# A change to a kernel

A Trainium2 kernel in raw Bass. Each change is traced through the code before it is run; then its result is given, and at the end why.

## The inputs

The reference program's inputs, by name, type and shape:

~~~text
x: float32 [1250, 1024]
src: int32 [20000]
dst: int32 [20000]
L0_gnn_rms_w: float32 [1024]
L0_gnn_W_down: float32 [1024, 256]
L0_gnn_Wl: float32 [256, 256]
L0_gnn_Wr: float32 [256, 256]
L0_gnn_att: float32 [4, 64]
L0_gnn_W_up: float32 [256, 1024]
L0_ffn_w_gate: float32 [352, 1024]
L0_ffn_w_up: float32 [352, 1024]
L0_ffn_w_down: float32 [1024, 352]
~~~

## The kernel

This version passes the check below. Parts that the changes do not touch are left out, as marked.

~~~python
from contextlib import ExitStack
import concourse.bass as bass
from concourse import mybir
N, IN, HID, H, D = 1250, 1024, 256, 4, 64
E, INTER, FP4 = 20000, 352, 16
P = 128
NB = 10
BN = N // NB
TILES = -(-E // P)
STEPS = TILES + NB - 1
PAIRS = STEPS // 2
PADDED = STEPS + 4
KC = IN // P
CH = 2 * BN
CHUNKS = N // CH
PARTS = 3
W2 = 2 * HID
GU = 2 * INTER
NQ = IN // FP4
NQH = INTER // FP4
EXT = 2 * H + 1
BIG = 1e30
FAR = 5000.0
RING = 4
SPLIT = 112
QCOLS = (P, P, INTER - 2 * P)
MAGIC = 1.5 * 2.0 ** 22
class Chain:
    def __init__(self, engine, semaphore):
        self.engine, self.semaphore, self.base, self.k = engine, semaphore, 0, 0
    def link(self, instruction):
        instruction.then_inc(self.semaphore, 1)
        self.k += 1
        self.engine.wait_ge(self.semaphore, self.base + self.k)
    def enter(self, index, each):
        self.before, self.each = self.base + self.k, each
        self.base, self.k = self.before + index * each, 0
    def leave(self, times):
        assert self.k == self.each, self.k
        self.base, self.k = self.before + times * self.each, 0
def gnn_ffn(nc, x, xT, src, dst, rms, w_down, w_lr, att, w_up, f_gu, f_down, out, xl_table, gu_table, dn_table):
    fp32, bf16, i32 = mybir.dt.float32, mybir.dt.bfloat16, mybir.dt.int32
    ALU, ACT, AX = mybir.AluOpType, mybir.ActivationFunctionType, mybir.AxisListType
    ctx = ExitStack()
    with ctx:
        def sb(name, shape, dt=fp32):
            return ctx.enter_context(nc.sbuf_tensor(name, shape, dt))
        def sem(name):
            return ctx.enter_context(nc.semaphore(name))
# ... lines 50 to 52 left out
            def __init__(self, at=0):
                self.at = at
            def take(self, *shape, parts=P):
                size = 1
                for n in shape:
                    size *= n
                view = arena[0:parts, self.at:self.at + size]
                self.at += size
                assert self.at <= STEPS * HID
                if len(shape) == 1:
                    return view
                names = "abcd"[:len(shape)]
                return view.rearrange(f"p ({' '.join(names)}) -> p {' '.join(names)}",
                                      **{c: n for c, n in zip(names[1:], shape[1:])})
# ... lines 67 to 83 left out
        q_out = c0.take(IN)
        q_turned = c0.take(KC, P)
        c1 = Cursor()
        gu_sb = c1.take(KC, GU)
        dn_sb = c1.take(3, IN)
        wu_sb = c1.take(2, IN)
        x1 = c1.take(NB, IN, parts=BN)
        attended = c1.take(HID, parts=BN)
        attendedT = c1.take(2, BN)
        f_y = c1.take(IN, parts=BN)
        f_v = c1.take(IN, parts=BN)
        f_w = c1.take(IN, parts=BN)
        f_m = c1.take(IN, parts=BN)
        f_q = c1.take(IN, parts=BN)
        xqT = c1.take(KC, BN)
        h_e = c1.take(INTER, parts=BN)
        h_s = c1.take(INTER, parts=BN)
        h_y = c1.take(INTER, parts=BN)
        h_v = c1.take(INTER, parts=BN)
        h_w = c1.take(INTER, parts=BN)
        h_m = c1.take(INTER, parts=BN)
        h_q = c1.take(INTER, parts=BN)
        hqT = c1.take(3, BN)
        f_out = c1.take(IN, parts=BN)
        merged = c1.take(NB, HID, parts=BN)
        xl_back = c1.take(NB, HID, parts=BN)
        xr_all = sb("xr_all", [P, NB * PARTS * HID // 2])
        xr_parts = xr_all[0:BN, :].bitcast(bf16).rearrange("p (b a f) -> p b a f", b=NB, a=PARTS)
        self_parts = sb("self_parts", [BN, NB, PARTS, H], bf16)
# ... lines 113 to 136 left out
        q_max = sb("q_max", [P, NQ])
        q_scale = sb("q_scale", [P, NQ])
        stats = sb("stats", [BN, 2, 6])
        mean_var = sb("mean_var", [BN, NB, 2])
        mv = sb("mv", [BN, 2])
        wait_taker = sb("wait_taker", [BN, 3])
        r_a = sb("r_a", [BN, NB])
        r_y = sb("r_y", [BN, NB])
        r_t = sb("r_t", [BN, NB])
        r_half = sb("r_half", [BN, NB])
        neg_mean = sb("neg_mean", [BN, NB])
        extras = xr_all[:, 0:STEPS * EXT].rearrange("p (s e) -> p s e", e=EXT)
        seg_last = sb("seg_last", [PAIRS, 256])
        node_ext = sb("node_ext", [BN, NB, EXT])
        psum = ctx.enter_context(nc.psum_tensor("psum", [P, 8, 512], fp32))
        bank = [psum[:, n, :] for n in range(8)]
# ... lines 153 to 183 left out
            sem(n) for n in ("edges_in", "params_in", "xT_in", "x_in", "lr_in", "att_in"))
        edges_blank, iotas_done, ones_done, idents_done = (
            sem(n) for n in ("edges_blank", "iotas_done", "ones_done", "idents_done"))
        dve_own, act_own, pool_own = sem("dve_own"), sem("act_own"), sem("pool_own")
        passed_ready, tile_no_ready, chosen_ready, step_edges_ready, tables_ready = (
            sem(n) for n in ("passed_ready", "tile_no_ready", "chosen_ready", "step_edges_ready", "tables_ready"))
        wd_ready, c_ready, c_copied, cw_ready, cw_copied = (
# ... lines 191 to 195 left out
        wq_in, wq_ready, wq_turned, wq_copied, wq_stored = (
            sem(n) for n in ("wq_in", "wq_ready", "wq_turned", "wq_copied", "wq_stored"))
        q_exact_in, q_exact = sem("q_exact_in"), sem("q_exact")
# ... lines 199 to 203 left out
        scores_ready, pairs_ready, pairs_copied, ends_ready, ends_turned, runs_ready, runs_turned, max_ready, max_turned = (
            sem(n) for n in ("scores_ready", "pairs_ready", "pairs_copied", "ends_ready", "ends_turned",
                             "runs_ready", "runs_turned", "max_ready", "max_turned"))
        shifted, exp_in, exp_done, sums_open, weighted_ready, step_summed = (
            sem(n) for n in ("shifted", "exp_in", "exp_done", "sums_open", "weighted_ready", "step_summed"))
        merged_ready, zeros_done = sem("merged_ready"), sem("zeros_done")
        weights_back, x_back = sem("weights_back"), sem("x_back")
        attended_ready, attended_turned, attended_copied, up_ready, x1_ready = (
            sem(n) for n in ("attended_ready", "attended_turned", "attended_copied", "up_ready", "x1_ready"))
        f_var_ready, f_power_ready, norm_in, normed, xq_ready, xq_turned, xq_copied = (
            sem(n) for n in ("f_var_ready", "f_power_ready", "norm_in", "normed", "xq_ready", "xq_turned", "xq_copied"))
        gu_ready, rounding_in, h_read, hq_ready, hq_turned, hq_copied, down_ready, out_ready, out_stored = (
            sem(n) for n in ("gu_ready", "rounding_in", "h_read", "hq_ready", "hq_turned", "hq_copied", "down_ready",
                             "out_ready", "out_stored"))
        block = ctx.enter_context(nc.Block())
        FP4_TILES = 6
        DN_TILES = 4
        def gu_rows(t):
            return P if t < 5 else GU - 5 * P
        WQ_STORES = FP4_TILES + 2 * DN_TILES
# ... lines 224 to 235 left out
        def _(sp):
            sp.wait_ge(edges_blank, 1)
            for t, edges in enumerate((src, dst)):
                full = E // P - P
                sp.dma_start(edge_i[:, t, 0, :], edges[0:P * P].rearrange("(p e) -> p e", p=P)).then_inc(edges_in, 16)
                sp.dma_start(edge_i[0:full, t, 1, :],
                             edges[P * P:(P + full) * P].rearrange("(p e) -> p e", p=full)).then_inc(edges_in, 16)
                sp.dma_start(edge_i[full:full + 1, t, 1, 0:E % P],
                             edges[(P + full) * P:E].rearrange("(p e) -> p e", p=1)).then_inc(edges_in, 16)
            sp.dma_start(wd_sb, w_down.rearrange("(c p) f -> p c f", p=P)).then_inc(params_in, 16)
            sp.dma_start(rms_sb[:, :], rms).then_inc(params_in, 16)
            sp.dma_start(xT_sb, xT.rearrange("(c p) n -> p c n", p=P)).then_inc(xT_in, 16)
            sp.dma_start(wlr_sb, w_lr.rearrange("(c p) f -> p c f", p=P)).then_inc(lr_in, 16)
            xv = x.rearrange("(b p) f -> p b f", p=BN)
            sp.dma_start(x_rows[0:SPLIT], xv[0:SPLIT]).then_inc(x_in, 16)
            sp.dma_start(x_rows[SPLIT:BN], xv[SPLIT:BN]).then_inc(x_in, 16)
            sp.dma_start(att_row[:, :], att.partition_broadcast(P)).then_inc(att_in, 16)
            dn_v = f_down.rearrange("(t j p) i -> t p j i", j=2, p=P)
            gu_t = gu_table.rearrange("(c p) n -> p c n", p=P)
            for t in range(FP4_TILES + DN_TILES):
                if t:
                    sp.wait_ge(q_exact_in, t)
                if t < FP4_TILES:
                    n = gu_rows(t)
                    sp.dma_start(q_in[0:n], f_gu[t * P:t * P + n, :]).then_inc(wq_in, 16)
                else:
                    sp.dma_start(q_in[:, 0:2 * INTER].rearrange("p (j i) -> p j i", j=2),
                                 dn_v[t - FP4_TILES]).then_inc(wq_in, 16)
                if t:
                    store_quantised(sp, t - 1, gu_t)
            store_quantised(sp, FP4_TILES + DN_TILES - 1, gu_t)
            sp.wait_ge(lr_scaled, 2 * NB)
            tv = xl_table.rearrange("(b p) f -> p b f", p=BN)
            sp.dma_start(tv[0:SPLIT], xl_sb[0:SPLIT, :, :]).then_inc(xl_stored, 16)
            sp.dma_start(tv[SPLIT:BN], xl_sb[SPLIT:BN, :, :]).then_inc(xl_stored, 16)
            sp.wait_ge(step_summed, PAIRS)
            sp.wait_ge(weighted_ready, PAIRS)
            sp.dma_start(xl_back[0:SPLIT], tv[0:SPLIT]).then_inc(xl_in, 16)
            sp.dma_start(xl_back[SPLIT:BN], tv[SPLIT:BN]).then_inc(xl_in, 16)
            sp.wait_ge(wq_stored, 16 * WQ_STORES)
            sp.dma_start(wu_sb, w_up.rearrange("(c p) f -> p c f", p=P)).then_inc(weights_back, 16)
            sp.dma_start(gu_sb, gu_table.rearrange("(c p) n -> p c n", p=P)).then_inc(weights_back, 16)
            sp.dma_start(dn_sb[:, 0:2, :], dn_table[0:2 * P].rearrange("(c p) n -> p c n", p=P)).then_inc(weights_back, 16)
            sp.dma_start(dn_sb[0:QCOLS[2], 2, :], dn_table[2 * P:INTER]).then_inc(weights_back, 16)
            sp.dma_start(x1[0:SPLIT], xv[0:SPLIT]).then_inc(x_back, 16)
            sp.dma_start(x1[SPLIT:BN], xv[SPLIT:BN]).then_inc(x_back, 16)
            with sp.Fori(0, NB) as b:
                sp.wait_ge(out_ready, b + 2)
                sp.dma_start(out[bass.ds(b * BN, SPLIT), :], f_out[0:SPLIT]).then_inc(out_stored, 16)
                sp.dma_start(out[bass.ds(b * BN + SPLIT, BN - SPLIT), :], f_out[SPLIT:BN]).then_inc(out_stored, 16)
            sp.wait_ge(out_stored, 32 * NB)
        @block.gpsimd
        def _(pool):
            nc.gpsimd.iota(count_i[:, :], pattern=[[1, STEPS]], base=0, channel_multiplier=0).then_inc(iotas_done, 1)
            nc.gpsimd.iota(part_i[:, :], pattern=[[P, 2]], base=0, channel_multiplier=1).then_inc(iotas_done, 1)
            nc.gpsimd.iota(slide_i[:, :], pattern=[[1, P + 3]], base=-1, channel_multiplier=-1).then_inc(iotas_done, 1)
            pool.wait_ge(var_ready, 2)
            nc.gpsimd.tensor_tensor(r_y[:, :], r_a[:, :], r_half[:, :], ALU.pow).then_inc(power_ready, 1)
            pool.wait_ge(xl_stored, 32)
            pool.wait_ge(tables_ready, 1)
            pool.wait_ge(split_done, CHUNKS)
            pool.wait_ge(wq_stored, 16 * WQ_STORES)
            for s in range(STEPS):
                if s >= RING:
                    pool.wait_ge(gathered_in[s % RING], 16 * (s // RING))
                nc.gpsimd.indirect_dma_start(
                    out=gathered[:, s, :], out_offset=None, in_=xl_table[:, :],
                    in_offset=bass.IndirectOffsetOnAxis(ap=idx[:, s:s + 1], axis=0),
                ).then_inc(gathered_in[s % RING], 16)
            with pool.Fori(0, NB) as b:
                pool.wait_ge(f_var_ready, b + 1)
                nc.gpsimd.tensor_tensor(r_y[:, 0:1], r_a[:, 0:1], r_half[:, 0:1], ALU.pow).then_inc(f_power_ready, 1)
        @block.scalar
        def _(act):
            def exact_below(v, w, t):
                act.wait_ge(q_exact_in, t)
                nc.scalar.activation(w, v, ACT.Copy, scale=1.0 - 2.0 ** -24).then_inc(q_exact, 1)
            def turned_out(t):
# ... lines 314 to 376 left out
            for n in range(3):
# ... lines 378 to 381 left out
                else:
                    nc.scalar.activation(seg_pair, bank[2][0:PAIRS, 0:2 * P], ACT.Copy).then_inc(pairs_copied, 1)
            act.wait_ge(exp_in, 1)
            nc.scalar.activation(extras[:, :, 0:H], score[:, :, :], ACT.Exp).then_inc(exp_done, 1)
            nc.scalar.activation(extras[:, :, H:2 * H], dst_self[:, :, :], ACT.Exp, scale=-1.0).then_inc(exp_done, 1)
            with act.Fori(0, NB) as b:
                act.wait_ge(attended_turned, b + 1)
                nc.scalar.activation(attendedT, bank[0][:, 0:2 * BN].rearrange("p (c n) -> p c n", c=2),
                                     ACT.Copy).then_inc(attended_copied, 1)
                act.wait_ge(norm_in, b + 1)
                nc.scalar.activation(f_y, x1[:, bass.ds(b, 1), :].rearrange("p a f -> p (a f)"), ACT.Identity,
                                     bias=r_t[:, 1:2], scale=r_y[:, 1:2]).then_inc(normed, 1)
                act.wait_ge(rounding_in, 2 * b + 1)
                nc.scalar.activation(f_w, f_v, ACT.Copy, scale=1.0 - 2.0 ** -24).then_inc(q_exact, 1)
                for half in range(2):
                    act.wait_ge(xq_turned, 2 * b + half + 1)
                    nc.scalar.activation(xqT[:, 4 * half:4 * half + 4, :],
                                         bank[1 + half][:, 0:4 * BN].rearrange("p (c n) -> p c n", c=4),
                                         ACT.Copy).then_inc(xq_copied, 1)
                act.wait_ge(gu_ready, b + 1)
                nc.scalar.activation(h_e, bank[5][0:BN, 0:INTER], ACT.Exp, scale=-1.0).then_inc(h_read, 1)
                act.wait_ge(rounding_in, 2 * b + 2)
                nc.scalar.activation(h_w, h_v, ACT.Copy, scale=1.0 - 2.0 ** -24).then_inc(q_exact, 1)
                act.wait_ge(hq_turned, b + 1)
                nc.scalar.activation(hqT[:, 0:2, :], bank[7][:, 0:2 * BN].rearrange("p (c n) -> p c n", c=2),
                                     ACT.Copy).then_inc(hq_copied, 1)
                nc.scalar.activation(hqT[0:QCOLS[2], 2, :], bank[7][0:QCOLS[2], 2 * BN:3 * BN],
                                     ACT.Copy).then_inc(hq_copied, 1)
        @block.vector
        def _(dve):
            own = Chain(dve, dve_own)
            link = own.link
            nc.vector.memset(edge_i[:, 0, :, :], 0)
            nc.vector.memset(edge_i[:, 1, :, :], 4000).then_inc(edges_blank, 1)
            nc.vector.memset(ones[:, :], 1.0).then_inc(ones_done, 1)
            nc.vector.memset(wait_taker[:, 0:1], 0.0).then_inc(centred_ready, 2)
            nc.vector.memset(wait_taker[:, 1:2], 0.0).then_inc(out_ready, 1)
            link(nc.vector.memset(r_half[:, :], -0.5))
            dve.wait_ge(iotas_done, 3)
            link(nc.vector.tensor_copy(count_row[:, :], count_i[:, :]))
# ... lines 422 to 457 left out
            dve.wait_ge(params_in, 32)
            nc.vector.tensor_tensor(wd_sb, wd_sb, rms_sb[:, :].unsqueeze(2).broadcast_to([P, KC, HID]),
                                    ALU.mult).then_inc(wd_ready, 1)
            def quantise(y, v, w, m, q, n, width, exact_at, done):
                blocks = width // FP4
                def b3(a):
                    return a.rearrange("p (g e) -> p g e", e=FP4)
                def per_block(a):
                    return a[0:n, 0:blocks].unsqueeze(2).broadcast_to([n, blocks, FP4])
                link(nc.vector.tensor_reduce(q_max[0:n, 0:blocks], b3(y), AX.X, ALU.max, apply_absolute_value=True))
                link(nc.vector.tensor_scalar(q_scale[0:n, 0:blocks], q_max[0:n, 0:blocks], 1.0 / 6.0, 1e-12, ALU.mult, ALU.max))
                link(nc.vector.reciprocal(q_max[0:n, 0:blocks], q_scale[0:n, 0:blocks]))
                nc.vector.tensor_tensor(b3(v), b3(y), per_block(q_max), ALU.mult).then_inc(exact_at[0], 1)
                dve.wait_ge(*exact_at)
                link(nc.vector.tensor_scalar(m.bitcast(i32), v.bitcast(i32), 0x7F800000, None, ALU.bitwise_and))
                link(nc.vector.tensor_scalar(m, m, 1.0, MAGIC, ALU.max, ALU.mult))
                dve.wait_ge(q_exact, done)
                link(nc.vector.tensor_scalar(w.bitcast(i32), w.bitcast(i32), 1, None, ALU.bitwise_or))
                link(nc.vector.tensor_tensor(w, w, m, ALU.add))
                link(nc.vector.tensor_tensor(w, w, m, ALU.subtract))
                return nc.vector.tensor_tensor(b3(q), b3(w), per_block(q_scale), ALU.mult)
            Q_LINKS = 8
            for t in range(FP4_TILES + DN_TILES):
# ... lines 481 to 483 left out
                if t:
                    dve.wait_ge(wq_turned, 2 * t)
                quantise(q_in[0:n, 0:w], q_v[0:n, 0:w], q_w[0:n, 0:w], q_m[0:n, 0:w], q_out[0:n, 0:w],
                         n, w, (q_exact_in, t + 1), t + 1).then_inc(wq_ready, 1)
            dve.wait_ge(x_in, 32)
            for b in range(NB):
                for half in range(2):
# ... lines 491 to 598 left out
            def flat(a):
                return a.rearrange("p h e -> p (h e)")
# ... lines 601 to 671 left out
            for n in range(NB // 2):
                done = nc.vector.tensor_tensor(merged[:, 2 * n:2 * n + 2, :], merged[:, 2 * n:2 * n + 2, :],
                                               bank[n][0:BN, :].rearrange("p (b f) -> p b f", b=2), ALU.add)
            done.then_inc(merged_ready, 1)
            dve.wait_ge(merged_ready, 1)
            dve.wait_ge(x_back, 32)
            F_LINKS = 3 + 4 + 4 + 2 * Q_LINKS
            with dve.Fori(0, NB) as b:
                own.enter(b, F_LINKS)
                one = bass.ds(b, 1)
                nc.vector.tensor_tensor(attended.rearrange("p (h d) -> p h d", h=H),
                                        merged[:, one, :].rearrange("p a (h d) -> p (a h) d", h=H),
                                        self_score[:, one, :].rearrange("p a h -> p (a h)").unsqueeze(2).broadcast_to([BN, H, D]),
                                        ALU.mult).then_inc(attended_ready, 1)
                for half in range(2):
                    dve.wait_ge(up_ready, 2 * b + half + 1)
                    row = x1[:, one, half * 512:half * 512 + 512].rearrange("p a f -> p (a f)")
                    nc.vector.tensor_tensor(row, row, bank[3 + half][0:BN, :], ALU.add).then_inc(x1_ready, 1)
                dve.wait_ge(x1_ready, 2 * b + 2)
                nc.vector.memset(wait_taker[:, 2:3], 0.0)
                for half in range(2):
                    link(nc.vector.bn_stats(stats[:, half, :],
                                            x1[:, one, half * 512:half * 512 + 512].rearrange("p a f -> p (a f)")))
                    nc.vector.memset(wait_taker[:, 2:3], 0.0)
                link(nc.vector.bn_aggr(mv[:, :], stats[:, :, :].rearrange("p a b -> p (a b)")))
                nc.vector.tensor_scalar(r_a[:, 0:1], mv[:, 1:2], 1e-5, None, ALU.add).then_inc(f_var_ready, 1)
                dve.wait_ge(f_power_ready, b + 1)
                link(nc.vector.tensor_tensor(r_t[:, 0:1], r_y[:, 0:1], r_y[:, 0:1], ALU.mult))
                link(nc.vector.tensor_tensor(r_t[:, 0:1], r_t[:, 0:1], r_a[:, 0:1], ALU.mult))
                link(nc.vector.tensor_scalar(r_t[:, 0:1], r_t[:, 0:1], -0.5, 1.5, ALU.mult, ALU.add))
                link(nc.vector.tensor_tensor(r_y[:, 1:2], r_y[:, 0:1], r_t[:, 0:1], ALU.mult))
                nc.vector.scalar_tensor_tensor(r_t[:, 1:2], mv[:, 0:1], -1.0, r_y[:, 1:2], ALU.mult,
                                               ALU.mult).then_inc(norm_in, 1)
                dve.wait_ge(normed, b + 1)
                quantise(f_y, f_v, f_w, f_m, f_q, BN, IN, (rounding_in, 2 * b + 1), FP4_TILES + DN_TILES + 2 * b + 1).then_inc(xq_ready, 1)
                dve.wait_ge(h_read, b + 1)
                link(nc.vector.tensor_scalar(h_e, h_e, 1.0, None, ALU.add))
                link(nc.vector.reciprocal(h_e, h_e))
                link(nc.vector.tensor_tensor(h_s, bank[5][0:BN, 0:INTER], h_e, ALU.mult))
                link(nc.vector.tensor_tensor(h_y, h_s, bank[6][0:BN, 0:INTER], ALU.mult))
                quantise(h_y, h_v, h_w, h_m, h_q, BN, INTER, (rounding_in, 2 * b + 2), FP4_TILES + DN_TILES + 2 * b + 2).then_inc(hq_ready, 1)
                for half in range(2):
                    dve.wait_ge(down_ready, 2 * b + half + 1)
                    done = nc.vector.tensor_tensor(f_out[:, half * 512:half * 512 + 512],
                                                   x1[:, one, half * 512:half * 512 + 512].rearrange("p a f -> p (a f)"),
                                                   bank[3 + half][0:BN, :], ALU.add)
                done.then_inc(out_ready, 1)
                dve.wait_ge(out_stored, 32 * (b + 1))
            own.leave(NB)
        @block.tensor
        def _(pe):
            mm = nc.tensor.matmul
# ... lines 724 to 796 left out
            def blocks_of(g):
                return [pe.value_load(block_i[0:1, bass.ds(2 * g + u, 1)], min_val=0, max_val=NB - 1) for u in range(2)]
# ... lines 799 to 852 left out
            def sum_step(g, slot, blocks):
                pe.wait_ge(weighted_ready, g + 1)
                for u in range(2):
                    mm(sum_at[0:BN, bass.ds(blocks[u] * HID, HID)], wide_onehot[:, slot, u, :],
                              weighted[:, slot, u * HID:(u + 1) * HID], start=False, stop=True, skip_group_check=True)
                    last = mm(bank[5][0:BN, bass.ds(blocks[u] * EXT, EXT)], wide_onehot[:, slot, u, :],
                              extras[:, bass.ds(2 * g + u, 1), :].rearrange("p a e -> p (a e)"),
                              start=False, stop=True, skip_group_check=True)
                last.then_inc(step_summed, 1)
            with pe.Fori(0, (PAIRS - 1) // 2) as i:
                for u in range(2):
                    g = 2 * i + u
                    sum_step(g, u, blocks_of(g))
            sum_step(PAIRS - 1, 0, blocks_of(PAIRS - 1))
            pe.wait_ge(weights_back, 64)
            with pe.Fori(0, NB) as b:
                pe.wait_ge(attended_ready, b + 1)
                for c in range(2):
                    last = nc.tensor.transpose(bank[0][:, c * BN:(c + 1) * BN], attended[:, c * P:(c + 1) * P],
                                               ident[0:BN, 0:BN])
                last.then_inc(attended_turned, 1)
                pe.wait_ge(attended_copied, b + 1)
                pe.wait_ge(out_ready, b + 1)
                for half in range(2):
                    for c in range(2):
                        last = mm(bank[3 + half][0:BN, :], attendedT[:, c, :], wu_sb[:, c, half * 512:half * 512 + 512],
                                  start=(c == 0), stop=(c == 1))
                    last.then_inc(up_ready, 1)
                pe.wait_ge(xq_ready, b + 1)
                for half in range(2):
                    for c in range(4):
                        k = 4 * half + c
                        last = nc.tensor.transpose(bank[1 + half][:, c * BN:(c + 1) * BN], f_q[:, k * P:(k + 1) * P],
                                                   ident[0:BN, 0:BN])
                    last.then_inc(xq_turned, 1)
                pe.wait_ge(xq_copied, 2 * b + 2)
                for k in range(KC):
                    for half in range(2):
                        last = mm(bank[5 + half][0:BN, 0:INTER], xqT[:, k, :], gu_sb[:, k, half * INTER:(half + 1) * INTER],
                                  start=(k == 0), stop=(k == KC - 1))
                last.then_inc(gu_ready, 1)
                pe.wait_ge(hq_ready, b + 1)
                for k in range(3):
                    last = nc.tensor.transpose(bank[7][0:QCOLS[k], k * BN:(k + 1) * BN], h_q[:, k * P:k * P + QCOLS[k]],
                                               ident[0:BN, 0:BN])
                last.then_inc(hq_turned, 1)
                pe.wait_ge(hq_copied, 2 * b + 2)
                pe.wait_ge(x1_ready, 2 * b + 2)
                for half in range(2):
                    for k in range(3):
                        last = mm(bank[3 + half][0:BN, :], hqT[0:QCOLS[k], k, :], dn_sb[0:QCOLS[k], k, half * 512:half * 512 + 512],
                                  start=(k == 0), stop=(k == 2))
                    last.then_inc(down_ready, 1)
def kernel(x, src, dst, L0_gnn_rms_w, L0_gnn_W_down, L0_gnn_Wl, L0_gnn_Wr, L0_gnn_att, L0_gnn_W_up,
           L0_ffn_w_gate, L0_ffn_w_up, L0_ffn_w_down):
    import numpy as np
    import concourse.bacc as bacc
# ... lines 910 to 926 left out
    args = [nc.dram_tensor(name, a.shape, mybir.dt.from_np(a.dtype), kind="ExternalInput").ap()
            for name, a in arrays.items()]
    fp32 = mybir.dt.float32
    out = nc.dram_tensor("out", (N, IN), fp32, kind="ExternalOutput").ap()
    xl_table = nc.dram_tensor("xl_table", (N, HID), fp32, kind="Internal").ap()
    gu_table = nc.dram_tensor("gu_table", (IN, GU), fp32, kind="Internal").ap()
    dn_table = nc.dram_tensor("dn_table", (INTER, IN), fp32, kind="Internal").ap()
# ... lines 934 to 937 left out
~~~

## The check

Each version is built for the chip and then run in the instruction-level simulator with its race detector on. The run must end, and the outputs must be finite and agree with the reference within bounds. A version can fail by a data race, a semaphore race, a deadlock, NaN or inf, wrong values, a read of memory that it has not written, or a refusal by the build. The simulator fills memory that was never written with NaN and refuses most reads of bytes that still belong to an earlier tile.

## Change 1, to the kernel above

~~~diff
--- before.py
+++ after.py
@@ -22,6 +22,8 @@
 BIG = 1e30
 FAR = 5000.0
 RING = 4
+UP_BANKS = ((3, 4), (1, 2))
+DOWN_BANKS = (0, 3)
 SPLIT = 112
 QCOLS = (P, P, INTER - 2 * P)
 MAGIC = 1.5 * 2.0 ** 22
@@ -84,12 +86,15 @@
         q_out = c0.take(IN)
         q_turned = c0.take(KC, P)
         c1 = Cursor()
+        xl_back = c1.take(NB, HID, parts=BN)
         gu_sb = c1.take(KC, GU)
         dn_sb = c1.take(3, IN)
         wu_sb = c1.take(2, IN)
         x1 = c1.take(NB, IN, parts=BN)
-        attended = c1.take(HID, parts=BN)
-        attendedT = c1.take(2, BN)
+        BACK_STEPS = -(-c1.at // HID)
+        merged = c1.take(NB, HID, parts=BN)
+        attended = c1.take(2, HID, parts=BN)
+        attendedT = c1.take(2, 2, BN)
         f_y = c1.take(IN, parts=BN)
         f_v = c1.take(IN, parts=BN)
         f_w = c1.take(IN, parts=BN)
@@ -104,9 +109,6 @@
         h_m = c1.take(INTER, parts=BN)
         h_q = c1.take(INTER, parts=BN)
         hqT = c1.take(3, BN)
-        f_out = c1.take(IN, parts=BN)
-        merged = c1.take(NB, HID, parts=BN)
-        xl_back = c1.take(NB, HID, parts=BN)
         xr_all = sb("xr_all", [P, NB * PARTS * HID // 2])
         xr_parts = xr_all[0:BN, :].bitcast(bf16).rearrange("p (b a f) -> p b a f", b=NB, a=PARTS)
         self_parts = sb("self_parts", [BN, NB, PARTS, H], bf16)
@@ -145,6 +147,7 @@
         r_t = sb("r_t", [BN, NB])
         r_half = sb("r_half", [BN, NB])
         neg_mean = sb("neg_mean", [BN, NB])
+        shift = neg_mean
         extras = xr_all[:, 0:STEPS * EXT].rearrange("p (s e) -> p s e", e=EXT)
         seg_last = sb("seg_last", [PAIRS, 256])
         node_ext = sb("node_ext", [BN, NB, EXT])
@@ -184,7 +187,7 @@
             sem(n) for n in ("edges_in", "params_in", "xT_in", "x_in", "lr_in", "att_in"))
         edges_blank, iotas_done, ones_done, idents_done = (
             sem(n) for n in ("edges_blank", "iotas_done", "ones_done", "idents_done"))
-        dve_own, act_own, pool_own = sem("dve_own"), sem("act_own"), sem("pool_own")
+        dve_own = sem("dve_own")
         passed_ready, tile_no_ready, chosen_ready, step_edges_ready, tables_ready = (
             sem(n) for n in ("passed_ready", "tile_no_ready", "chosen_ready", "step_edges_ready", "tables_ready"))
         wd_ready, c_ready, c_copied, cw_ready, cw_copied = (
@@ -204,17 +207,19 @@
         scores_ready, pairs_ready, pairs_copied, ends_ready, ends_turned, runs_ready, runs_turned, max_ready, max_turned = (
             sem(n) for n in ("scores_ready", "pairs_ready", "pairs_copied", "ends_ready", "ends_turned",
                              "runs_ready", "runs_turned", "max_ready", "max_turned"))
-        shifted, exp_in, exp_done, sums_open, weighted_ready, step_summed = (
-            sem(n) for n in ("shifted", "exp_in", "exp_done", "sums_open", "weighted_ready", "step_summed"))
-        merged_ready, zeros_done = sem("merged_ready"), sem("zeros_done")
+        shifted, exp_in, exp_done, weighted_ready, step_summed = (
+            sem(n) for n in ("shifted", "exp_in", "exp_done", "weighted_ready", "step_summed"))
+        zeros_done = sem("zeros_done")
         weights_back, x_back = sem("weights_back"), sem("x_back")
         attended_ready, attended_turned, attended_copied, up_ready, x1_ready = (
             sem(n) for n in ("attended_ready", "attended_turned", "attended_copied", "up_ready", "x1_ready"))
-        f_var_ready, f_power_ready, norm_in, normed, xq_ready, xq_turned, xq_copied = (
-            sem(n) for n in ("f_var_ready", "f_power_ready", "norm_in", "normed", "xq_ready", "xq_turned", "xq_copied"))
-        gu_ready, rounding_in, h_read, hq_ready, hq_turned, hq_copied, down_ready, out_ready, out_stored = (
-            sem(n) for n in ("gu_ready", "rounding_in", "h_read", "hq_ready", "hq_turned", "hq_copied", "down_ready",
-                             "out_ready", "out_stored"))
+        f_var_ready, f_power_ready, norm_in, normed, x_rounding_in, x_exact, xq_ready, xq_turned, xq_copied = (
+            sem(n) for n in ("f_var_ready", "f_power_ready", "norm_in", "normed", "x_rounding_in", "x_exact", "xq_ready",
+                             "xq_turned", "xq_copied"))
+        gu_ready, gate_read, gu_used, h_rounding_in, h_exact, hq_ready, hq_turned, hq_copied = (
+            sem(n) for n in ("gu_ready", "gate_read", "gu_used", "h_rounding_in", "h_exact", "hq_ready", "hq_turned",
+                             "hq_copied"))
+        down_ready, out_ready, out_stored = sem("down_ready"), sem("out_ready"), sem("out_stored")
         block = ctx.enter_context(nc.Block())
         FP4_TILES = 6
         DN_TILES = 4
@@ -268,21 +273,21 @@
             tv = xl_table.rearrange("(b p) f -> p b f", p=BN)
             sp.dma_start(tv[0:SPLIT], xl_sb[0:SPLIT, :, :]).then_inc(xl_stored, 16)
             sp.dma_start(tv[SPLIT:BN], xl_sb[SPLIT:BN, :, :]).then_inc(xl_stored, 16)
-            sp.wait_ge(step_summed, PAIRS)
-            sp.wait_ge(weighted_ready, PAIRS)
+            sp.wait_ge(weighted_ready, BACK_STEPS // 2)
             sp.dma_start(xl_back[0:SPLIT], tv[0:SPLIT]).then_inc(xl_in, 16)
             sp.dma_start(xl_back[SPLIT:BN], tv[SPLIT:BN]).then_inc(xl_in, 16)
+            sp.dma_start(x1[0:SPLIT], xv[0:SPLIT]).then_inc(x_back, 16)
+            sp.dma_start(x1[SPLIT:BN], xv[SPLIT:BN]).then_inc(x_back, 16)
+            sp.dma_start(wu_sb, w_up.rearrange("(c p) f -> p c f", p=P)).then_inc(weights_back, 16)
             sp.wait_ge(wq_stored, 16 * WQ_STORES)
-            sp.dma_start(wu_sb, w_up.rearrange("(c p) f -> p c f", p=P)).then_inc(weights_back, 16)
             sp.dma_start(gu_sb, gu_table.rearrange("(c p) n -> p c n", p=P)).then_inc(weights_back, 16)
             sp.dma_start(dn_sb[:, 0:2, :], dn_table[0:2 * P].rearrange("(c p) n -> p c n", p=P)).then_inc(weights_back, 16)
             sp.dma_start(dn_sb[0:QCOLS[2], 2, :], dn_table[2 * P:INTER]).then_inc(weights_back, 16)
-            sp.dma_start(x1[0:SPLIT], xv[0:SPLIT]).then_inc(x_back, 16)
-            sp.dma_start(x1[SPLIT:BN], xv[SPLIT:BN]).then_inc(x_back, 16)
             with sp.Fori(0, NB) as b:
-                sp.wait_ge(out_ready, b + 2)
-                sp.dma_start(out[bass.ds(b * BN, SPLIT), :], f_out[0:SPLIT]).then_inc(out_stored, 16)
-                sp.dma_start(out[bass.ds(b * BN + SPLIT, BN - SPLIT), :], f_out[SPLIT:BN]).then_inc(out_stored, 16)
+                sp.wait_ge(out_ready, b + 1)
+                one = x1[:, bass.ds(b, 1), :].rearrange("p a f -> p (a f)")
+                sp.dma_start(out[bass.ds(b * BN, SPLIT), :], one[0:SPLIT]).then_inc(out_stored, 16)
+                sp.dma_start(out[bass.ds(b * BN + SPLIT, BN - SPLIT), :], one[SPLIT:BN]).then_inc(out_stored, 16)
             sp.wait_ge(out_stored, 32 * NB)
         @block.gpsimd
         def _(pool):
@@ -302,9 +307,8 @@
                     out=gathered[:, s, :], out_offset=None, in_=xl_table[:, :],
                     in_offset=bass.IndirectOffsetOnAxis(ap=idx[:, s:s + 1], axis=0),
                 ).then_inc(gathered_in[s % RING], 16)
-            with pool.Fori(0, NB) as b:
-                pool.wait_ge(f_var_ready, b + 1)
-                nc.gpsimd.tensor_tensor(r_y[:, 0:1], r_a[:, 0:1], r_half[:, 0:1], ALU.pow).then_inc(f_power_ready, 1)
+            pool.wait_ge(f_var_ready, 1)
+            nc.gpsimd.tensor_tensor(r_y[:, :], r_a[:, :], r_half[:, :], ALU.pow).then_inc(f_power_ready, 1)
         @block.scalar
         def _(act):
             def exact_below(v, w, t):
@@ -384,29 +388,71 @@
             act.wait_ge(exp_in, 1)
             nc.scalar.activation(extras[:, :, 0:H], score[:, :, :], ACT.Exp).then_inc(exp_done, 1)
             nc.scalar.activation(extras[:, :, H:2 * H], dst_self[:, :, :], ACT.Exp, scale=-1.0).then_inc(exp_done, 1)
-            with act.Fori(0, NB) as b:
+            def attended_out(b, slot):
                 act.wait_ge(attended_turned, b + 1)
-                nc.scalar.activation(attendedT, bank[0][:, 0:2 * BN].rearrange("p (c n) -> p c n", c=2),
+                if not isinstance(b, int):
+                    act.wait_ge(up_ready, 2 * b - 2)
+                nc.scalar.activation(attendedT[:, slot, :, :],
+                                     bank[(0, 7)[slot]][:, 0:2 * BN].rearrange("p (c n) -> p c n", c=2),
                                      ACT.Copy).then_inc(attended_copied, 1)
-                act.wait_ge(norm_in, b + 1)
+            attended_out(0, 0)
+            attended_out(1, 1)
+            with act.Fori(0, NB // 2 - 1) as i:
+                attended_out(2 * i + 2, 0)
+                attended_out(2 * i + 3, 1)
+            def normalise(b):
                 nc.scalar.activation(f_y, x1[:, bass.ds(b, 1), :].rearrange("p a f -> p (a f)"), ACT.Identity,
-                                     bias=r_t[:, 1:2], scale=r_y[:, 1:2]).then_inc(normed, 1)
-                act.wait_ge(rounding_in, 2 * b + 1)
-                nc.scalar.activation(f_w, f_v, ACT.Copy, scale=1.0 - 2.0 ** -24).then_inc(q_exact, 1)
+                                     bias=shift[:, bass.ds(b, 1)], scale=r_y[:, bass.ds(b, 1)]).then_inc(normed, 1)
+            def below_x(b):
+                act.wait_ge(x_rounding_in, b + 1)
+                nc.scalar.activation(f_w, f_v, ACT.Copy, scale=1.0 - 2.0 ** -24).then_inc(x_exact, 1)
+            def xqT_out(b):
                 for half in range(2):
                     act.wait_ge(xq_turned, 2 * b + half + 1)
                     nc.scalar.activation(xqT[:, 4 * half:4 * half + 4, :],
                                          bank[1 + half][:, 0:4 * BN].rearrange("p (c n) -> p c n", c=4),
                                          ACT.Copy).then_inc(xq_copied, 1)
+            def gate_exp(b):
                 act.wait_ge(gu_ready, b + 1)
-                nc.scalar.activation(h_e, bank[5][0:BN, 0:INTER], ACT.Exp, scale=-1.0).then_inc(h_read, 1)
-                act.wait_ge(rounding_in, 2 * b + 2)
-                nc.scalar.activation(h_w, h_v, ACT.Copy, scale=1.0 - 2.0 ** -24).then_inc(q_exact, 1)
+                nc.scalar.activation(h_e, bank[5][0:BN, 0:INTER], ACT.Exp, scale=-1.0).then_inc(gate_read, 1)
+            def below_h(b):
+                act.wait_ge(h_rounding_in, b + 1)
+                nc.scalar.activation(h_w, h_v, ACT.Copy, scale=1.0 - 2.0 ** -24).then_inc(h_exact, 1)
+            def hqT_out(b):
                 act.wait_ge(hq_turned, b + 1)
                 nc.scalar.activation(hqT[:, 0:2, :], bank[7][:, 0:2 * BN].rearrange("p (c n) -> p c n", c=2),
                                      ACT.Copy).then_inc(hq_copied, 1)
                 nc.scalar.activation(hqT[0:QCOLS[2], 2, :], bank[7][0:QCOLS[2], 2 * BN:3 * BN],
                                      ACT.Copy).then_inc(hq_copied, 1)
+            act.wait_ge(norm_in, 2)
+            normalise(0)
+            below_x(0)
+            normalise(1)
+            xqT_out(0)
+            below_x(1)
+            normalise(2)
+            gate_exp(0)
+            xqT_out(1)
+            below_h(0)
+            with act.Fori(0, NB - 3) as i:
+                b = i + 1
+                below_x(b + 1)
+                normalise(b + 2)
+                gate_exp(b)
+                hqT_out(b - 1)
+                xqT_out(b + 1)
+                below_h(b)
+            b = NB - 2
+            below_x(b + 1)
+            gate_exp(b)
+            hqT_out(b - 1)
+            xqT_out(b + 1)
+            below_h(b)
+            b = NB - 1
+            gate_exp(b)
+            hqT_out(b - 1)
+            below_h(b)
+            hqT_out(b)
         @block.vector
         def _(dve):
             own = Chain(dve, dve_own)
@@ -415,7 +461,6 @@
             nc.vector.memset(edge_i[:, 1, :, :], 4000).then_inc(edges_blank, 1)
             nc.vector.memset(ones[:, :], 1.0).then_inc(ones_done, 1)
             nc.vector.memset(wait_taker[:, 0:1], 0.0).then_inc(centred_ready, 2)
-            nc.vector.memset(wait_taker[:, 1:2], 0.0).then_inc(out_ready, 1)
             link(nc.vector.memset(r_half[:, :], -0.5))
             dve.wait_ge(iotas_done, 3)
             link(nc.vector.tensor_copy(count_row[:, :], count_i[:, :]))
@@ -458,7 +503,7 @@
             dve.wait_ge(params_in, 32)
             nc.vector.tensor_tensor(wd_sb, wd_sb, rms_sb[:, :].unsqueeze(2).broadcast_to([P, KC, HID]),
                                     ALU.mult).then_inc(wd_ready, 1)
-            def quantise(y, v, w, m, q, n, width, exact_at, done):
+            def quantise(y, v, w, m, q, n, width, rounding, exact, count):
                 blocks = width // FP4
                 def b3(a):
                     return a.rearrange("p (g e) -> p g e", e=FP4)
@@ -467,11 +512,11 @@
                 link(nc.vector.tensor_reduce(q_max[0:n, 0:blocks], b3(y), AX.X, ALU.max, apply_absolute_value=True))
                 link(nc.vector.tensor_scalar(q_scale[0:n, 0:blocks], q_max[0:n, 0:blocks], 1.0 / 6.0, 1e-12, ALU.mult, ALU.max))
                 link(nc.vector.reciprocal(q_max[0:n, 0:blocks], q_scale[0:n, 0:blocks]))
-                nc.vector.tensor_tensor(b3(v), b3(y), per_block(q_max), ALU.mult).then_inc(exact_at[0], 1)
-                dve.wait_ge(*exact_at)
+                nc.vector.tensor_tensor(b3(v), b3(y), per_block(q_max), ALU.mult).then_inc(rounding, 1)
+                dve.wait_ge(rounding, count)
                 link(nc.vector.tensor_scalar(m.bitcast(i32), v.bitcast(i32), 0x7F800000, None, ALU.bitwise_and))
                 link(nc.vector.tensor_scalar(m, m, 1.0, MAGIC, ALU.max, ALU.mult))
-                dve.wait_ge(q_exact, done)
+                dve.wait_ge(exact, count)
                 link(nc.vector.tensor_scalar(w.bitcast(i32), w.bitcast(i32), 1, None, ALU.bitwise_or))
                 link(nc.vector.tensor_tensor(w, w, m, ALU.add))
                 link(nc.vector.tensor_tensor(w, w, m, ALU.subtract))
@@ -484,7 +529,7 @@
                 if t:
                     dve.wait_ge(wq_turned, 2 * t)
                 quantise(q_in[0:n, 0:w], q_v[0:n, 0:w], q_w[0:n, 0:w], q_m[0:n, 0:w], q_out[0:n, 0:w],
-                         n, w, (q_exact_in, t + 1), t + 1).then_inc(wq_ready, 1)
+                         n, w, q_exact_in, q_exact, t + 1).then_inc(wq_ready, 1)
             dve.wait_ge(x_in, 32)
             for b in range(NB):
                 for half in range(2):
@@ -672,21 +717,18 @@
             for n in range(NB // 2):
                 done = nc.vector.tensor_tensor(merged[:, 2 * n:2 * n + 2, :], merged[:, 2 * n:2 * n + 2, :],
                                                bank[n][0:BN, :].rearrange("p (b f) -> p b f", b=2), ALU.add)
-            done.then_inc(merged_ready, 1)
-            dve.wait_ge(merged_ready, 1)
-            dve.wait_ge(x_back, 32)
-            F_LINKS = 3 + 4 + 4 + 2 * Q_LINKS
-            with dve.Fori(0, NB) as b:
-                own.enter(b, F_LINKS)
+            link(done)
+            def attend(b, slot):
+                nc.vector.tensor_tensor(attended[:, slot, :].rearrange("p (h d) -> p h d", h=H),
+                                        merged[:, bass.ds(b, 1), :].rearrange("p a (h d) -> p (a h) d", h=H),
+                                        self_score[:, bass.ds(b, 1), :].rearrange("p a h -> p (a h)").unsqueeze(2).broadcast_to([BN, H, D]),
+                                        ALU.mult).then_inc(attended_ready, 1)
+            def first_residual(b, slot):
                 one = bass.ds(b, 1)
-                nc.vector.tensor_tensor(attended.rearrange("p (h d) -> p h d", h=H),
-                                        merged[:, one, :].rearrange("p a (h d) -> p (a h) d", h=H),
-                                        self_score[:, one, :].rearrange("p a h -> p (a h)").unsqueeze(2).broadcast_to([BN, H, D]),
-                                        ALU.mult).then_inc(attended_ready, 1)
                 for half in range(2):
                     dve.wait_ge(up_ready, 2 * b + half + 1)
                     row = x1[:, one, half * 512:half * 512 + 512].rearrange("p a f -> p (a f)")
-                    nc.vector.tensor_tensor(row, row, bank[3 + half][0:BN, :], ALU.add).then_inc(x1_ready, 1)
+                    nc.vector.tensor_tensor(row, row, bank[UP_BANKS[slot][half]][0:BN, :], ALU.add).then_inc(x1_ready, 1)
                 dve.wait_ge(x1_ready, 2 * b + 2)
                 nc.vector.memset(wait_taker[:, 2:3], 0.0)
                 for half in range(2):
@@ -694,30 +736,62 @@
                                             x1[:, one, half * 512:half * 512 + 512].rearrange("p a f -> p (a f)")))
                     nc.vector.memset(wait_taker[:, 2:3], 0.0)
                 link(nc.vector.bn_aggr(mv[:, :], stats[:, :, :].rearrange("p a b -> p (a b)")))
-                nc.vector.tensor_scalar(r_a[:, 0:1], mv[:, 1:2], 1e-5, None, ALU.add).then_inc(f_var_ready, 1)
-                dve.wait_ge(f_power_ready, b + 1)
-                link(nc.vector.tensor_tensor(r_t[:, 0:1], r_y[:, 0:1], r_y[:, 0:1], ALU.mult))
-                link(nc.vector.tensor_tensor(r_t[:, 0:1], r_t[:, 0:1], r_a[:, 0:1], ALU.mult))
-                link(nc.vector.tensor_scalar(r_t[:, 0:1], r_t[:, 0:1], -0.5, 1.5, ALU.mult, ALU.add))
-                link(nc.vector.tensor_tensor(r_y[:, 1:2], r_y[:, 0:1], r_t[:, 0:1], ALU.mult))
-                nc.vector.scalar_tensor_tensor(r_t[:, 1:2], mv[:, 0:1], -1.0, r_y[:, 1:2], ALU.mult,
-                                               ALU.mult).then_inc(norm_in, 1)
+                link(nc.vector.tensor_copy(mean_var[:, one, :].rearrange("p a b -> p (a b)"), mv[:, :]))
+            attend(0, 0)
+            attend(1, 1)
+            dve.wait_ge(x_back, 32)
+            with dve.Fori(0, NB // 2 - 1) as i:
+                own.enter(i, 4 * 2)
+                for u in range(2):
+                    dve.wait_ge(attended_turned, 2 * i + u + 1)
+                    attend(2 * i + 2 + u, u)
+                    first_residual(2 * i + u, u)
+            own.leave(NB // 2 - 1)
+            first_residual(NB - 2, 0)
+            first_residual(NB - 1, 1)
+            nc.vector.tensor_scalar(r_a[:, :], mean_var[:, :, 1], 1e-5, None, ALU.add).then_inc(f_var_ready, 1)
+            dve.wait_ge(f_power_ready, 1)
+            link(nc.vector.tensor_tensor(r_t[:, :], r_y[:, :], r_y[:, :], ALU.mult))
+            link(nc.vector.tensor_tensor(r_t[:, :], r_t[:, :], r_a[:, :], ALU.mult))
+            link(nc.vector.tensor_scalar(r_t[:, :], r_t[:, :], -0.5, 1.5, ALU.mult, ALU.add))
+            nc.vector.tensor_tensor(r_y[:, :], r_y[:, :], r_t[:, :], ALU.mult).then_inc(norm_in, 1)
+            dve.wait_ge(norm_in, 1)
+            nc.vector.scalar_tensor_tensor(shift[:, :], mean_var[:, :, 0], -1.0, r_y[:, :], ALU.mult,
+                                           ALU.mult).then_inc(norm_in, 1)
+            def quantise_x(b):
                 dve.wait_ge(normed, b + 1)
-                quantise(f_y, f_v, f_w, f_m, f_q, BN, IN, (rounding_in, 2 * b + 1), FP4_TILES + DN_TILES + 2 * b + 1).then_inc(xq_ready, 1)
-                dve.wait_ge(h_read, b + 1)
+                if not isinstance(b, int) or b:
+                    dve.wait_ge(xq_turned, 2 * b)
+                quantise(f_y, f_v, f_w, f_m, f_q, BN, IN, x_rounding_in, x_exact, b + 1).then_inc(xq_ready, 1)
+            def hidden(b):
+                dve.wait_ge(gate_read, b + 1)
                 link(nc.vector.tensor_scalar(h_e, h_e, 1.0, None, ALU.add))
                 link(nc.vector.reciprocal(h_e, h_e))
                 link(nc.vector.tensor_tensor(h_s, bank[5][0:BN, 0:INTER], h_e, ALU.mult))
-                link(nc.vector.tensor_tensor(h_y, h_s, bank[6][0:BN, 0:INTER], ALU.mult))
-                quantise(h_y, h_v, h_w, h_m, h_q, BN, INTER, (rounding_in, 2 * b + 2), FP4_TILES + DN_TILES + 2 * b + 2).then_inc(hq_ready, 1)
+                nc.vector.tensor_tensor(h_y, h_s, bank[6][0:BN, 0:INTER], ALU.mult).then_inc(gu_used, 1)
+                dve.wait_ge(gu_used, b + 1)
+                if not isinstance(b, int) or b:
+                    dve.wait_ge(hq_turned, b)
+                quantise(h_y, h_v, h_w, h_m, h_q, BN, INTER, h_rounding_in, h_exact, b + 1).then_inc(hq_ready, 1)
+            def second_residual(b):
                 for half in range(2):
                     dve.wait_ge(down_ready, 2 * b + half + 1)
-                    done = nc.vector.tensor_tensor(f_out[:, half * 512:half * 512 + 512],
-                                                   x1[:, one, half * 512:half * 512 + 512].rearrange("p a f -> p (a f)"),
-                                                   bank[3 + half][0:BN, :], ALU.add)
+                    row = x1[:, bass.ds(b, 1), half * 512:half * 512 + 512].rearrange("p a f -> p (a f)")
+                    done = nc.vector.tensor_tensor(row, row, bank[DOWN_BANKS[half]][0:BN, :], ALU.add)
                 done.then_inc(out_ready, 1)
-                dve.wait_ge(out_stored, 32 * (b + 1))
-            own.leave(NB)
+            quantise_x(0)
+            quantise_x(1)
+            hidden(0)
+            with dve.Fori(0, NB - 2) as i:
+                own.enter(i, 2 * Q_LINKS + 3)
+                b = i + 1
+                quantise_x(b + 1)
+                hidden(b)
+                second_residual(b - 1)
+            own.leave(NB - 2)
+            hidden(NB - 1)
+            second_residual(NB - 2)
+            second_residual(NB - 1)
         @block.tensor
         def _(pe):
             mm = nc.tensor.matmul
@@ -864,20 +938,39 @@
                     g = 2 * i + u
                     sum_step(g, u, blocks_of(g))
             sum_step(PAIRS - 1, 0, blocks_of(PAIRS - 1))
-            pe.wait_ge(weights_back, 64)
-            with pe.Fori(0, NB) as b:
+            def turn_attended(b, slot):
                 pe.wait_ge(attended_ready, b + 1)
                 for c in range(2):
-                    last = nc.tensor.transpose(bank[0][:, c * BN:(c + 1) * BN], attended[:, c * P:(c + 1) * P],
+                    last = nc.tensor.transpose(bank[(0, 7)[slot]][:, c * BN:(c + 1) * BN],
+                                               attended[:, slot, c * P:(c + 1) * P],
                                                ident[0:BN, 0:BN])
                 last.then_inc(attended_turned, 1)
+            def project_up(b, slot):
                 pe.wait_ge(attended_copied, b + 1)
-                pe.wait_ge(out_ready, b + 1)
+                if not isinstance(b, int):
+                    pe.wait_ge(x1_ready, 2 * b - 2)
                 for half in range(2):
                     for c in range(2):
-                        last = mm(bank[3 + half][0:BN, :], attendedT[:, c, :], wu_sb[:, c, half * 512:half * 512 + 512],
-                                  start=(c == 0), stop=(c == 1))
+                        last = mm(bank[UP_BANKS[slot][half]][0:BN, :], attendedT[:, slot, c, :],
+                                  wu_sb[:, c, half * 512:half * 512 + 512], start=(c == 0), stop=(c == 1))
                     last.then_inc(up_ready, 1)
+            pe.wait_ge(weights_back, 16)
+            turn_attended(0, 0)
+            turn_attended(1, 1)
+            project_up(0, 0)
+            turn_attended(2, 0)
+            project_up(1, 1)
+            with pe.Fori(0, NB // 2 - 2) as i:
+                turn_attended(2 * i + 3, 1)
+                project_up(2 * i + 2, 0)
+                turn_attended(2 * i + 4, 0)
+                project_up(2 * i + 3, 1)
+            turn_attended(NB - 1, 1)
+            pe.wait_ge(x1_ready, 2 * (NB - 3))
+            project_up(NB - 2, 0)
+            pe.wait_ge(x1_ready, 2 * (NB - 2))
+            project_up(NB - 1, 1)
+            def turn_xq(b):
                 pe.wait_ge(xq_ready, b + 1)
                 for half in range(2):
                     for c in range(4):
@@ -885,24 +978,46 @@
                         last = nc.tensor.transpose(bank[1 + half][:, c * BN:(c + 1) * BN], f_q[:, k * P:(k + 1) * P],
                                                    ident[0:BN, 0:BN])
                     last.then_inc(xq_turned, 1)
+            def gate_up(b):
                 pe.wait_ge(xq_copied, 2 * b + 2)
+                if not isinstance(b, int) or b:
+                    pe.wait_ge(gu_used, b)
                 for k in range(KC):
                     for half in range(2):
                         last = mm(bank[5 + half][0:BN, 0:INTER], xqT[:, k, :], gu_sb[:, k, half * INTER:(half + 1) * INTER],
                                   start=(k == 0), stop=(k == KC - 1))
                 last.then_inc(gu_ready, 1)
+            def turn_hq(b):
                 pe.wait_ge(hq_ready, b + 1)
                 for k in range(3):
                     last = nc.tensor.transpose(bank[7][0:QCOLS[k], k * BN:(k + 1) * BN], h_q[:, k * P:k * P + QCOLS[k]],
                                                ident[0:BN, 0:BN])
                 last.then_inc(hq_turned, 1)
+            def down(b):
                 pe.wait_ge(hq_copied, 2 * b + 2)
-                pe.wait_ge(x1_ready, 2 * b + 2)
+                if not isinstance(b, int) or b:
+                    pe.wait_ge(out_ready, b)
                 for half in range(2):
                     for k in range(3):
-                        last = mm(bank[3 + half][0:BN, :], hqT[0:QCOLS[k], k, :], dn_sb[0:QCOLS[k], k, half * 512:half * 512 + 512],
-                                  start=(k == 0), stop=(k == 2))
+                        last = mm(bank[DOWN_BANKS[half]][0:BN, :], hqT[0:QCOLS[k], k, :],
+                                  dn_sb[0:QCOLS[k], k, half * 512:half * 512 + 512], start=(k == 0), stop=(k == 2))
                     last.then_inc(down_ready, 1)
+            pe.wait_ge(x1_ready, 2 * NB)
+            pe.wait_ge(weights_back, 64)
+            turn_xq(0)
+            gate_up(0)
+            turn_xq(1)
+            with pe.Fori(0, NB - 2) as i:
+                b = i + 1
+                gate_up(b)
+                turn_hq(b - 1)
+                turn_xq(b + 1)
+                down(b - 1)
+            gate_up(NB - 1)
+            turn_hq(NB - 2)
+            down(NB - 2)
+            turn_hq(NB - 1)
+            down(NB - 1)
 def kernel(x, src, dst, L0_gnn_rms_w, L0_gnn_W_down, L0_gnn_Wl, L0_gnn_Wr, L0_gnn_att, L0_gnn_W_up,
            L0_ffn_w_gate, L0_ffn_w_up, L0_ffn_w_down):
     import numpy as np
~~~

### Trace

1. The diff, hunk by hunk.
- Constants: `UP_BANKS`, `DOWN_BANKS`.
- Arena: `xl_back` moves to the front of `c1`, `merged` follows `x1`, `attended`/`attendedT` get two slots, `f_out` goes. `BACK_STEPS` is the cursor after `x1`.
- `shift` aliases `neg_mean`.
- Semaphores: several are removed; `x_rounding_in`, `x_exact`, `gate_read`, `gu_used`, `h_rounding_in` and `h_exact` are added.
- SP: loads start at `weighted_ready, BACK_STEPS // 2`; the order is now xl_back, x1, wu, gu, dn; the store reads `x1`.
- Pool: one `pow` over all blocks.
- ACT: attention copies, then a pipelined FFN.
- DVE: attend and first residual first, then one normalisation, then a pipelined quantise/hidden/second residual.
- PE: the same split; `weights_back` is waited at 16, then at 64.

2. Arena. `xl_back` 2560 + `gu_sb` 5632 + `dn_sb` 3072 + `wu_sb` 2048 + `x1` 10240 = 23552 columns, so `BACK_STEPS` = 23552/256 = 92 and the wait is 46. Steps 0..91 of `gathered` are pairs 0..45, whose weighing is counted by 46 increments. The lines of the weighing (`weigh_source`) are left out, so the exact read is unseen, but the count matches the region. The rest stays under the `STEPS * HID` = 42496 assert, because the old total of about 36600 loses `f_out` and gains about 500.

3. Does `merged` (columns 23552 to 26112, steps 92 to 101) overwrite rows still to be weighed? Its producer is in left-out lines. The old `xl_in` came only after `weighted_ready` reached PAIRS, so the unchanged DVE wait on it must follow all weighing. Whether DVE has its own wait on `step_summed` before reading the sums is not printed; nothing is decided from it.

4. SP loads and their counts. `x_back` is waited at 32, the full total of its two DMAs. `weights_back` now gets `wu_sb` (+16), then `gu_sb`, then two `dn_sb` DMAs (+16 each), total 64. Between the `wu_sb` and `gu_sb` issues stands only `sp.wait_ge(wq_stored, 16 * WQ_STORES)`. Pool waited for that same count before any gather, so it is met at once by this time and says nothing of the `wu_sb` DMA. All four can be in flight together.

5. PE's new wait is `pe.wait_ge(weights_back, 16)`, followed by `project_up(0, 0)`, which reads `wu_sb`. Can 16 be reached without all of `wu_sb`? The Trainium skill's DMA page states that up to 16 engines finish independently, each posting its own +1 (HWDGE with fewer engines posts the remainder at once), and that two in-flight DMAs sharing one semaphore let a wait pass before the first has landed. For example, 12 increments of `wu_sb` plus 4 of `gu_sb` meet 16. FIFO issue from SP does not help, since completion is not FIFO per issuing engine.

6. Does another line close it? PE's next waits are `attended_ready`, `attended_copied` and, later, `x1_ready`. `attended_ready` stems from `merged`, which depends on `xl_in` and the sums, none of which follows the `wu_sb` DMA. `x_back` covers the x1 DMAs only. The 64 wait comes after every `project_up`. Nothing closes it. The old code waited for 64, the full total, before its loop. So the intermediate wait can be met by different increments.

7. Up phase, banks and slots. `project_up(2i+2, 0)` waits `x1_ready` 4i+2, which is `first_residual(2i)` finished, so banks 3 and 4 are free. `turn_attended(2i+4, 0)` rewrites bank 0 after `project_up(2i+2)` waited `attended_copied` 2i+3. `attended_out(b)` waits `up_ready` 2b−2, so `attendedT` of b−2 has been read. Trips i = 0..2 give up 2..7, then 8 and 9 by hand. Links per trip: 2 × 4 = 8, equal to `4 * 2`.

8. FFN middle trip b = 5. `gate_up(5)` waits `xq_copied` 12 and `gu_used` 5, so `xqT` is filled and banks 5 and 6 are read. `turn_xq(6)` rewrites banks 1 and 2 after that same `xq_copied` 12. `turn_hq(4)` rewrites bank 7 after `down(3)` waited `hq_copied` 8. `down(4)` waits `out_ready` 4, so banks 0 and 3 are read by `second_residual(3)`. `xqT_out(6)` comes after `turn_xq(6)`, issued behind `gate_up(5)`; the Trainium skill's TensorE page has matmuls complete in program order.

9. ACT scratch. `normalise(b + 2)` rewrites `f_y` after `x_rounding_in` b+2, posted by the instruction that last reads `f_y`. `gate_exp(b)` rewrites `h_e` behind `gu_used` b. `below_h(b)` follows `h_rounding_in` b+1, behind `hq_turned` b. DVE links: 8 + 8 + 3 = 19, equal to `2 * Q_LINKS + 3`.

10. Deadlock? ACT's b = 1..7 calls normalise up to block 9; the tail calls `below_x(9)`, `gate_exp(8)`, `gate_exp(9)`. DVE's `quantise_x(b+1)` needs `turn_xq(b)`, issued one trip earlier on PE. `hidden(b)` needs `gate_up(b)`, whose `gu_used` b is from the trip before. No cycle appears. `out_ready` b+1 gates each store of `x1`, which nobody rewrites later.

11. Weighing. The one open fault is the intermediate wait on `weights_back`: four unordered DMAs feed it, and 16 can be met by any mixture. Its form exists on every schedule, and the stale read of `wu_sb` is the possible consequence. It is met before the FFN. The likely report is a semaphore race; a data race on `wu_sb` is the second reading. The left-out `step_summed` wait is a smaller risk.

Verdict before the run: it fails with a semaphore race (chance of passing: 8 in 100).

### Result

The version failed with a semaphore race.

~~~text
SemaphoreRace: PE (I-3331) waits for semaphore $167 weights_back >= 16, which can be met by SP (I-117) (incremented it to 16) and also by SP (I-121) (incremented it to 64): on hardware the wait may pass after either.
~~~

## Trying a fix

Steps 4 to 6 found this fault: PE (I-3331) waits for `weights_back` >= 16, which SP's I-117 or I-121 can meet, since the loads finish unordered. The `wu_sb` load needs a semaphore of its own; the other three then total 48, so the later wait becomes 48.

~~~diff
--- before.py
+++ after.py
@@ -211,5 +211,5 @@
             sem(n) for n in ("shifted", "exp_in", "exp_done", "weighted_ready", "step_summed"))
         zeros_done = sem("zeros_done")
-        weights_back, x_back = sem("weights_back"), sem("x_back")
+        weights_back, x_back, wu_back = sem("weights_back"), sem("x_back"), sem("wu_back")
         attended_ready, attended_turned, attended_copied, up_ready, x1_ready = (
             sem(n) for n in ("attended_ready", "attended_turned", "attended_copied", "up_ready", "x1_ready"))
@@ -279,5 +279,5 @@
             sp.dma_start(x1[0:SPLIT], xv[0:SPLIT]).then_inc(x_back, 16)
             sp.dma_start(x1[SPLIT:BN], xv[SPLIT:BN]).then_inc(x_back, 16)
-            sp.dma_start(wu_sb, w_up.rearrange("(c p) f -> p c f", p=P)).then_inc(weights_back, 16)
+            sp.dma_start(wu_sb, w_up.rearrange("(c p) f -> p c f", p=P)).then_inc(wu_back, 16)
             sp.wait_ge(wq_stored, 16 * WQ_STORES)
             sp.dma_start(gu_sb, gu_table.rearrange("(c p) n -> p c n", p=P)).then_inc(weights_back, 16)
@@ -955,5 +955,5 @@
                                   wu_sb[:, c, half * 512:half * 512 + 512], start=(c == 0), stop=(c == 1))
                     last.then_inc(up_ready, 1)
-            pe.wait_ge(weights_back, 16)
+            pe.wait_ge(wu_back, 16)
             turn_attended(0, 0)
             turn_attended(1, 1)
@@ -1004,5 +1004,5 @@
                     last.then_inc(down_ready, 1)
             pe.wait_ge(x1_ready, 2 * NB)
-            pe.wait_ge(weights_back, 64)
+            pe.wait_ge(weights_back, 48)
             turn_xq(0)
             gate_up(0)
~~~

`wu_back` has one DMA and its wait is the full 16; `weights_back` has three DMAs and its wait is the full 48, so no partial count is left on either. The earlier wait still guards `project_up`, and the later one guards `gate_up` and `down`. One semaphore is added after several were removed. The remaining risk is a fault hidden until now, likely around the early reload of the arena or the left-out sum reads. Chance of passing: 81 in 100.

The patched version passed the check.

The run confirms that separate counts clear the report and that no further fault shows in the simulator; the patched version was not run on a chip. The patch cures the fault: the waits for 16 and for 48 are now full totals. It adds no order beyond the need and keeps the early loads and the split phases, at the price of one more semaphore. No other printed place needs the same mending.

## Why change 1 failed

The deciding rule is in the Trainium skill's DMA page: the engines of one DMA finish independently, so with several DMAs in flight on one semaphore an intermediate total does not tell whose data landed. A chip could therefore run the up projection on partly loaded `wu_sb`; this is harm by that page, not run. The kernel before the change waited for `weights_back` 64, a full total, ahead of every use.

The trace in hindsight. The verdict was right. Step 5 decided it, with the example of 12 increments from one load and 4 from another; step 6 showed that no later line protects `wu_sb`. Both hold.

Steps 2 and 3 rest partly on left-out lines of `weigh_source` and on unprinted waits before `merged`. The failing run alone does not settle these, but the patched version keeps the moved buffers and the wait for 46 and passed the check, so the `step_summed` doubt brought no failure there.

To carry over. When a change waits for part of the total of a semaphore that several DMAs in flight raise, check that every increment the wait does not count is ordered after the wait or after the increments it counts. Where one is not, give the load needed early its own semaphore and wait for its full count, or wait for the full total of the shared one.
